# A change to a kernel

A Trainium2 kernel in Tile. Each change is traced through the code before it is run; then its result is given, and at the end why.

## The inputs

From the reference program:

~~~python
kernel_name = 'mk_adj_resnorm_d2_adj_64_15752b'
def setup_inputs(seed: int = 0):
    np.random.seed(seed)
    _w = jnp.asarray
    def _rec_inputs():
        import jax
        import jax.numpy as jnp
        _gk = jax.random.key(seed)
        x = -0.0005207 + 1.001 * jax.random.normal(jax.random.fold_in(_gk, 1), (16, 1024, 64), jnp.float32)
        _w = (1.0 + jnp.arange(1024, dtype=jnp.float32)) ** -0.5
        _w = _w / _w.mean()
        _pij = jnp.clip(0.015625 * _w[:, None] * _w[None, :], 0.0, 1.0)
        _a = jax.random.uniform(jax.random.fold_in(_gk, 2), (1024, 1024)) < _pij
        _a = jnp.logical_or(_a, jnp.swapaxes(_a, -1, -2))
        _a = jnp.logical_or(_a, jnp.eye(1024, dtype=bool))
        _af = _a.astype(jnp.float32)
        _af = _af * jax.random.uniform(jax.random.fold_in(_gk, 3), (1024, 1024), jnp.float32, 0.05, 1)
        adj = _af
        return x, adj
    x, adj = _rec_inputs()
    def _L0_gnn_setup():
        import jax, jax.numpy as jnp
        import numpy as np
        B, N, C_IN, C_OUT = (16, 2048, 64, 64)
        key = jax.random.key(seed)
        ks = jax.random.split(key, 7)
        scale = 1.0 / np.sqrt(C_IN)
        return {'x': jax.random.normal(ks[0], (B, N, C_IN), dtype=jnp.float32), 'adj': jax.random.uniform(ks[1], (N, N), dtype=jnp.float32), 'Wq': jax.random.normal(ks[2], (C_OUT, C_IN), dtype=jnp.float32) * scale, 'bq': jax.random.normal(ks[3], (C_OUT,), dtype=jnp.float32) * scale, 'Wk': jax.random.normal(ks[4], (C_OUT, C_IN), dtype=jnp.float32) * scale, 'bk': jax.random.normal(ks[5], (C_OUT,), dtype=jnp.float32) * scale, 'Wv': jax.random.normal(ks[6], (C_OUT, C_IN), dtype=jnp.float32) * scale}
    _L0_gnn_all = _L0_gnn_setup()
    _L0_gnn_in = {k: v for k, v in _L0_gnn_all.items() if k in ('Wq', 'bq', 'Wk', 'bk', 'Wv', )}
    del _L0_gnn_all
    def _L1_gnn_setup():
        import jax, jax.numpy as jnp
        import numpy as np
        B, N, IN_SIZE, K, OUT = (32, 2048, 64, 2, 64)
        NUM_MATRICES = 2 * K + 1
        key = jax.random.key(seed)
        k1, k2, k3, k4 = jax.random.split(key, 4)
        inputs_and_state = jax.random.normal(k1, (B, N, IN_SIZE), dtype=jnp.float32)
        support0 = jax.random.uniform(k2, (N, N), dtype=jnp.float32) / N
        support1 = jax.random.uniform(k3, (N, N), dtype=jnp.float32) / N
        fan_in, fan_out = (IN_SIZE * NUM_MATRICES, OUT)
        std = 1.414 * np.sqrt(2.0 / (fan_in + fan_out))
        weight = jax.random.normal(k4, (fan_in, fan_out), dtype=jnp.float32) * std
        bias = jnp.zeros((OUT,), dtype=jnp.float32)
        return {'inputs_and_state': inputs_and_state, 'support0': support0, 'support1': support1, 'weight': weight, 'bias': bias}
    _L1_gnn_all = _L1_gnn_setup()
    _L1_gnn_in = {k: v for k, v in _L1_gnn_all.items() if k in ('weight', 'bias', )}
    del _L1_gnn_all
    return {
        "x": x,
        "adj": adj,
        "L0_gnn_Wq": _L0_gnn_in["Wq"],
        "L0_gnn_bq": _L0_gnn_in["bq"],
        "L0_gnn_Wk": _L0_gnn_in["Wk"],
        "L0_gnn_bk": _L0_gnn_in["bk"],
        "L0_gnn_Wv": _L0_gnn_in["Wv"],
        "L1_gnn_weight": _L1_gnn_in["weight"],
        "L1_gnn_bias": _L1_gnn_in["bias"],
    }
~~~

## The kernel

This version passes the check below. Parts that the changes do not touch are left out, as marked.

~~~python
from contextlib import ExitStack
import concourse.bass as bass
import concourse.tile as tile
from concourse import mybir
from concourse.bass import ts
from concourse.masks import make_identity
from concourse._compat import with_exitstack
FP = mybir.dt.float32
AF = mybir.ActivationFunctionType
ALU = mybir.AluOpType
AX = mybir.AxisListType
@with_exitstack
def gnn_kernel(
    ctx: ExitStack,
    tc: tile.TileContext,
    x: bass.AP,
    adjT: bass.AP,
    wqT: bass.AP,
    bq: bass.AP,
    wkT: bass.AP,
    bk: bass.AP,
    wvT: bass.AP,
# ... lines 23 to 25 left out
):
    nc = tc.nc
    N, B, C = out.shape
    P = 128
    K8 = N // P
    NP = B // 2
    HP = NP // 2
    H = 512
    G = 16
    EPS = 1e-5
    WARM = 7
    assert 2 * C == P and N == 2 * H and B * C == 2 * H and 2 * K8 == G and B == G
    const = ctx.enter_context(tc.tile_pool(name="const", bufs=1))
    big = ctx.enter_context(tc.tile_pool(name="big", bufs=1))
    small = ctx.enter_context(tc.tile_pool(name="small", bufs=4))
    att = ctx.enter_context(tc.tile_pool(name="att", bufs=2))
    psum = ExitStack()
    pf, pacc, psc = (
        to.enter_context(tc.tile_pool(name=name, bufs=bufs, space=bass.MemoryType.PSUM))
        for to, name, bufs in ((ctx, "pf", 2), (ctx, "pacc", 1), (psum, "psc", 2))
    )
    dram = ctx.enter_context(tc.tile_pool(name="dram", bufs=2, space=bass.MemoryType.DRAM))
    ctx.enter_context(tc.manual_schedule())
    half = [slice(j * C, (j + 1) * C) for j in range(2)]
    def f_tile(name):
        return pf.tile([P, H], FP, tag="f", name=name)
    def sc_tile(name):
        return psc.tile([P, N], FP, tag="sc", name=name)
    xs = big.tile([P, NP, K8, P], FP, tag="xs", name="xs")
    aT = big.tile([P, K8, N], FP, tag="aT", name="aT")
    g2 = const.tile([P, P], FP, tag="g2", name="g2")
    nc.vector.memset(g2, 0.0)
    early = att.tile([P, N], FP, tag="oT", name="early", bufs=1)
    wqk = early[0:C, 0:128].rearrange("p (s c) -> p s c", s=2)
    w1s = early[:, 256:576].rearrange("p (s c) -> p s c", s=5)
    wv2 = const.tile([P, P], FP, tag="wv2", name="wv2")
    nc.vector.memset(wv2, 0.0)
    bks = const.tile([C, 1], FP, tag="bks", name="bks")
    b1r = const.tile([1, C], FP, tag="b1r", name="b1r")
    a_in = adjT.rearrange("(k p) i -> p k i", p=P)
    x_in = x.rearrange("p q k b c -> p q k (b c)")
    def load_x(pairs, ks):
        nc.sync.dma_start(xs[:, pairs, ks], x_in[:, pairs, ks])
    def load_a(ks, r):
        nc.sync.dma_start(aT[:, ks, ts(r, H)], a_in[:, ks, ts(r, H)])
    first = slice(0, 2)
# ... lines 72 to 91 left out
    for _ in range(WARM):
        nc.tensor.matmul(idle[:, 0:P], g2, g2, start=True, stop=True)
    ident = const.tile([P, P], FP, tag="ident", name="ident")
    make_identity(nc, ident)
    expo = const.tile([P, G], FP, tag="expo", name="expo")
    nc.vector.memset(expo, -0.5)
    ones = const.tile([1, P], FP, tag="ones", name="ones")
    nc.vector.memset(ones, 1.0)
    def centred(w):
        rows, n, _ = w.shape
        s = small.tile([P, n], FP, tag="cs", name="cs")
        nc.vector.tensor_reduce(s[0:rows], w, AX.X, ALU.add)
        nc.vector.scalar_tensor_tensor(
            w, s[0:rows, :, None].to_broadcast([rows, n, C]), -1.0 / C, w, op0=ALU.mult, op1=ALU.add
        )
    w3 = const.tile([P, 3, C], FP, tag="w3", name="w3")
    w24 = const.tile([P, C], FP, tag="w24", name="w24")
    def value_weights():
        for j in range(2):
            centred(wv2[half[j], None, half[j]])
    def mix_weights():
        nc.vector.tensor_add(w24, w1s[:, 2], w1s[:, 4])
        nc.vector.tensor_scalar(w3[:, 0], w24, 2.0, None, op0=ALU.mult)
        nc.vector.tensor_add(w3[:, 1], w1s[:, 1], w1s[:, 3])
        nc.vector.tensor_sub(w3[:, 2], w1s[:, 0], w24)
        for j in range(2):
            nc.vector.tensor_add(w3[half[j], 2], w3[half[j], 2], ident[half[j], half[j]])
        centred(w3)
    UY = big.tile([P, K8, 2 * H], FP, tag="uy", name="UY")
    XB = big.tile([P, K8, 2 * H], FP, tag="xb", name="XB")
    K4 = K8 // 2
    Q = H // 2
    S = big.tile([P, 3, K4, H], FP, tag="s", name="S")
    def a_block(r, c):
        return aT[:, K4 * c : K4 * (c + 1), H * r : H * (r + 1)]
    SIDE = {
        1: a_block(0, 0), 2: a_block(0, 1), 3: S[:, 2], 4: a_block(1, 1),
        5: S[:, 0], 6: S[:, 1], 7: a_block(1, 0),
    }
    def sums_of_adj(*which):
        for n in which:
            out, x, y, op = {
                3: (SIDE[7], SIDE[1], SIDE[7], ALU.subtract),
                2: (SIDE[6], SIDE[4], SIDE[7], ALU.subtract),
                1: (SIDE[5], SIDE[6], SIDE[1], ALU.add),
                4: (SIDE[3], SIDE[2], SIDE[6], ALU.subtract),
            }[n]
            nc.vector.tensor_tensor(out, x, y, op)
    def quarter(big_tile, h, r, c):
        t = big_tile[:, K4 * r : K4 * (r + 1), h * H + c * Q : h * H + (c + 1) * Q]
        return t.rearrange("p k (q f) -> p q k f", q=2)
    def x_quarter(h, r, c):
        q = HP * h + 2 * c
        return xs[:, q : q + 2, K4 * r : K4 * (r + 1)]
    def into(big_tile, h):
        def d(r, c, group):
            i = K4 * r + group[0]
            t = big_tile[:, i : i + len(group), h * H + c * Q : h * H + (c + 1) * Q]
            return t.rearrange("p g (q f) -> p g q f", q=2)
        return d
    def into_x(h):
        def d(r, c, group):
            q, i = HP * h + 2 * c, K4 * r + group[0]
            return xs[:, q : q + 2, i : i + len(group)].rearrange("p q g f -> p g q f")
        return d
    def place(t):
        return t.rearrange("p (k q f) -> p q k f", k=K4, q=2)
    FIRST = {
        1: "u=", 2: "00=", 4: "10=", 6: "10+p u+p", 7: "10+p 11=", 5: "11+p u+p", 3: "01=",
    }
    SECOND = {
        1: "u=", 2: "00=", 6: "u+p", 7: "10= 11=", 4: "10+p", 5: "11+p u+p", 3: "01=",
    }
    THIRD = {
# ... lines 166 to 168 left out
    class Hop:
        def __init__(self, b, d, t, u, todo):
            self.b, self.d, self.u, self.todo = b, d, u, todo
            self.side = {1: b(0, 0), 2: b(1, 0), 3: b(1, 1), 4: t[3], 5: t[0], 6: t[1], 7: t[2]}
        def sums(self, *which):
            b, s = self.b, self.side
            for n in which:
                out, x, y = {
                    1: (s[5], b(0, 1), b(0, 0)), 2: (s[6], b(1, 1), s[5]),
                    3: (s[7], s[6], b(0, 0)), 4: (s[4], b(1, 0), s[6]),
                }[n]
                nc.vector.tensor_tensor(out, x, y, ALU.subtract)
        def unit(self, po, n, i, k, split, start):
            for t in range(2 if split else 1):
                w = C if split else P
                j = i * P + t * w
                nc.tensor.matmul(
                    po[t * w : (t + 1) * w], SIDE[n][:, k, j : j + w], self.side[n][:, :, k, :],
                    start=start, stop=True, skip_group_check=True,
                )
        def product(self, po, n, group, split, first=True):
            for g, i in enumerate(group):
                for k in range(K4):
                    self.unit(po[:, ts(g, Q)], n, i, k, split, first and g % 2 == 0 and k == 0)
        def evict(self, po, n, group, copy=nc.vector.tensor_copy):
            po = po[:, 0 : len(group) * Q].rearrange("p (g q f) -> p g q f", q=2, f=P)
            u = self.u[:, group[0] : group[-1] + 1].rearrange("p g (q f) -> p g q f", q=2)
            for op in self.todo[n].split():
                if op == "u=":
                    copy(u, po)
                elif op == "u+p":
                    nc.vector.tensor_tensor(u, po, u, ALU.add)
                else:
                    d = self.d(int(op[0]), int(op[1]), group)
                    x, y = {"=": (po, u), "+p": (po, d), "+u": (u, d)}[op[2:]]
                    nc.vector.tensor_tensor(d, x, y, ALU.add)
    A4 = P // 32
    XT, GT, ACC, PU, OT, SQ, RSTD, X0T, XM = ({} for _ in range(9))
    def by_block(t):
        return t.rearrange("c (k a n) -> c a k n", k=K8, a=A4)
    def by_place(t):
        return t.rearrange("c (a k n) -> c a k n", k=K8, a=A4)
    def rows(p):
        return xs[:, p].rearrange("p k (b c) -> p (k b) c", b=2)
    def xT(p):
        if p not in XT:
            XT[p] = att.tile([P, N], FP, tag="xT", name="xT")
        return XT[p]
    def first_xT(b):
        pt = f_tile("pt")
        for k in range(4):
            nc.tensor.transpose(pt[:, ts(k, P)], xs[:, 0, 4 * b + k], ident)
        return lambda: nc.scalar.activation(
            by_place(xT(0))[:, :, 4 * b : 4 * b + 4],
            pt.rearrange("c (k a n) -> c a k n", k=4, a=A4), AF.Copy,
        )
    def transposed(p, dst):
        t = att.tile([P, N], FP, tag="t", name="blocks", bufs=1)
        nc.vector.transpose(
            t.rearrange("p (b k n) -> p k b n", b=A4, k=K8),
            xs[:, p].rearrange("p k (b n) -> p k b n", b=A4),
        )
        d = dram.tile([P, N], FP, tag="d", name="d")
        nc.sync.dma_start(d, t)
        for b in range(A4):
            nc.sync.dma_start(
                dst[32 * b : 32 * b + 32].rearrange("c (a w) -> c a w", a=A4),
                d.rearrange("(a c) (b w) -> b c a w", a=A4, b=A4)[b],
            )
    def project(p):
        GT[p] = att.tile([P, N], FP, tag="GT", name="GT")
        pq = [f_tile(f"pq{j}") for j in range(2)]
        for b in range(2):
            for j in range(2):
                nc.tensor.matmul(
                    pq[j][half[b]], g2[half[j], half[j]], xT(p)[half[j], ts(b, H)],
                    start=True, stop=True,
                )
        def evict():
            for j in range(2):
                for b in range(2):
                    g = by_block(GT[p])[half[j], 2 * b : 2 * b + 2]
                    q = pq[j][half[b]].rearrange("c (a k n) -> c a k n", a=2, k=K8)
                    if j == 0:
                        nc.vector.tensor_scalar(g, q, gb[half[b]], None, op0=ALU.add)
                    else:
                        nc.scalar.activation(g, q, AF.Identity, bias=gb[half[b]])
        return evict
    def means(p):
        XM[p] = small.tile([P, G], FP, tag="xm", name="xm", bufs=NP)
        nc.vector.tensor_reduce(XM[p], rows(p), AX.X, ALU.add)
        nc.vector.tensor_scalar(XM[p], XM[p], 1.0 / C, None, op0=ALU.mult)
    def centre(p):
        nc.vector.tensor_tensor(
            rows(p), rows(p), XM[p][:, :, None].to_broadcast([P, G, C]), ALU.subtract
        )
    def scores(p, m):
        sc = [sc_tile(f"sc{j}") for j in range(2)]
        for h in range(2):
            for j in range(2):
                nc.tensor.matmul(
                    sc[j][:, ts(h, H)], GT[p][half[j], ts(m, P)], xT(p)[half[j], ts(h, H)],
                    start=True, stop=True,
                )
        return sc
    def exps(p, m, sc):
        sm = small.tile([P, 2], FP, tag="es", name="es")
        es = []
        for j in range(2):
            nm = small.tile([P, 1], FP, tag="nm", name="nm")
            nc.vector.tensor_reduce(nm, sc[j], AX.X, ALU.max, negate=True)
            e = att.tile([P, N], FP, tag="e", name="e", bufs=4)
            nc.scalar.activation(e, sc[j], AF.Exp, bias=nm, accum_out=sm[:, j : j + 1])
            es.append(e)
        PU[p, m] = (es, sm)
    def scaled(p, m):
        es, sm = PU[p, m]
        ri = small.tile([P, 2], FP, tag="ri", name="ri")
        nc.vector.reciprocal(ri, sm)
        us = small.tile([P, 2, C], FP, tag="us", name="us")
        nc.vector.tensor_tensor(
            us, UY[:, m, ts(p, P)].rearrange("p (j c) -> p j c", j=2),
            ri[:, :, None].to_broadcast([P, 2, C]), ALU.mult,
        )
        PU[p, m] = (es, us)
    def weighted(p, m):
        if m == 0:
            ACC[p] = pacc.tile([P, N], FP, tag="acc", name="acc")
        es, us = PU.pop((p, m))
        for h in range(2):
            for j in range(2):
                nc.tensor.matmul(
                    ACC[p][half[j], ts(h, H)], us[:, j], es[j][:, ts(h, H)],
                    start=(m == 0), stop=(m == K8 - 1),
                )
    def attended(p):
        OT[p] = att.tile([P, N], FP, tag="oT", name="oT", bufs=1)
        nc.scalar.activation(by_block(OT[p]), by_place(ACC.pop(p)), AF.Copy)
    def values(p, po=None):
        po = po or [f_tile(f"po{j}") for j in range(2)]
        for k in range(K8):
            for t in range(2):
                for j in range(2):
                    n = k * P + t * C
                    nc.tensor.matmul(
                        po[j][half[t], ts(k, C)], OT[p][half[j], n : n + C], wv2[half[j], half[j]],
                        start=True, stop=True,
                    )
        def add(j):
            r = xs[:, p, :, half[j]]
            nc.vector.tensor_add(r, po[j].rearrange("p (k c) -> p k c", c=C), r)
        return [lambda j=j: add(j) for j in range(2)]
    def inv_std(sq, n):
        var = small.tile([P, n], FP, tag="var", name="var")
        rows_ = var.rearrange("p (s r) -> p s r", s=sq.shape[1]) if len(sq.shape) == 4 else var
        nc.vector.tensor_reduce(rows_, sq, AX.X, ALU.add)
        nc.vector.tensor_scalar(var, var, EPS, None, op0=ALU.add)
        rstd = small.tile([P, n], FP, tag="rstd", name="rstd", bufs=8)
        nc.gpsimd.tensor_tensor(rstd, var, expo[:, 0:n], ALU.pow)
        return rstd
    def squared(p):
        SQ[p] = att.tile([P, G, C], FP, tag="t", name="sq", bufs=1)
        nc.scalar.activation(SQ[p], rows(p), AF.Square, scale=C**-0.5)
    def spread(p):
        RSTD[p] = inv_std(SQ.pop(p), G)
    def normed(p):
        rstd = RSTD.pop(p)[:, :, None].to_broadcast([P, G, C])
        nc.vector.tensor_tensor(rows(p), rows(p), rstd, ALU.mult)
    def x0T(p):
        X0T[p] = att.tile([P, N], FP, tag="oT", name="x0T", bufs=1)
        transposed(p, X0T[p])
    def x0T_in_order(p):
        t = att.tile([P, N], FP, tag="o", name="x0T_k", bufs=1)
        nc.scalar.activation(by_block(t), by_place(X0T[p]), AF.Copy)
        X0T[p] = t
    def mix(p, kk, pm=None):
        pm = pm or [f_tile(f"pm{j}") for j in range(2)]
        pm = [t.rearrange("p (s k c) -> p s k c", s=4, k=2) for t in pm]
        for k in range(2):
            for j in range(2):
                nc.tensor.matmul(
                    pm[j][:, 0:3, k], X0T[p][half[j], ts(kk + k, P)], w3[half[j]],
                    start=True, stop=True,
                )
        def part(dst, j):
            return dst[:, kk : kk + 2, p * P + j * C : p * P + (j + 1) * C]
        def by_scalar():
            for j in range(2):
                nc.scalar.activation(part(UY, j), pm[j][:, 0], AF.Copy)
                nc.scalar.activation(part(XB, j), pm[j][:, 1], AF.Copy)
        def by_vector():
            for j in range(2):
                nc.vector.tensor_tensor(
                    xs[:, p, kk : kk + 2, half[j]], pm[j][:, 2],
                    bias[:, None, :].to_broadcast([P, 2, C]), ALU.add,
                )
        return by_scalar, by_vector
    u = att.tile([P, K4, Q], FP, tag="u", name="u", bufs=1)
    ONE = [(i,) for i in range(K4)]
    ALL = tuple(range(K4))
    t = [quarter(XB, 0, r, c) for r, c in ((0, 1), (0, 0), (1, 0), (1, 1))]
    hop_0 = Hop(lambda r, c: x_quarter(0, r, c), into(UY, 0), t, u, FIRST)
    t = [quarter(XB, 1, r, c) for r in range(2) for c in range(2)]
    hop_1 = Hop(lambda r, c: x_quarter(1, r, c), into(UY, 1), t, u, SECOND)
    def stream(n, places):
        for k in range(K4):
            for i in range(K4):
                hop_0.unit(places[i], n, i, k, False, k == 0 and i % 2 == 0)
# ... lines 377 to 398 left out
    gb = const.tile([P, 1], FP, tag="gb", name="gb")
    nc.vector.tensor_copy(gb, pg[:, C : C + 1])
    bias = const.tile([P, C], FP, tag="bias", name="bias")
    nc.vector.tensor_copy(bias, pg[:, P : P + C])
    hop_0.evict(pu[1], 2, ALL)
    sums_of_adj(3)
    pv = pacc.tile([P, N], FP, tag="acc", name="pv")
    hop_0.product(pv, 4, (0, 1), False)
    project(0)()
    sums_of_adj(2)
    hop_0.product(pv[:, H:], 4, (2, 3), False)
    hop_0.evict(pv, 4, ALL)
    sc = scores(0, 0)
    exps(0, 0, sc)
    y = [[quarter(UY, 0, r, c) for c in range(2)] for r in range(2)]
    hop_z = Hop(lambda r, c: y[r][c], into(XB, 0), (y[0][1], y[1][1], y[0][0], y[1][0]), u, THIRD)
    runs = []
    for hop, orders in (
        (hop_0, (((6, 7), ONE), ((5, 3), ONE))),
        (hop_1, (((1, 2), ONE), ((6, 7, 4), ONE), ((5, 3), ONE))),
        (hop_z, (((1, 2), ONE), ((5, 3), ONE), ((6, 7, 4), ONE))),
    ):
        runs += [(hop, n, g) for order, groups in orders for g in groups for n in order]
    more = {(0, 1), (0, 3), (HP + 1, 3), (HP + 2, 3), (NP - 1, 2), (NP - 1, 3)}
    ahead, behind_all = {}, {
        (0, 0): [lambda: transposed(1, xT(1))], (0, 3): [value_weights], (0, 4): [mix_weights],
        (1, 0): [lambda: hop_1.sums(1)], (1, 5): [lambda: hop_1.sums(2)],
        (2, 0): [lambda: hop_1.sums(4)],
        (HP + 2, 5): [lambda: hop_z.sums(2)], (HP + 2, 6): [lambda: hop_z.sums(3)],
        (HP + 2, 7): [lambda: hop_z.sums(4)],
    }
    ahead.update({
        (0, 1): [lambda: sums_of_adj(1)], (0, 2): [lambda: sums_of_adj(4)],
        (2, 0): [lambda: hop_1.sums(3)], (HP + 1, 4): [lambda: hop_z.sums(1)],
    })
    def later(step, do, p):
        behind_all.setdefault(step, []).append(lambda: do(p))
    for p in range(NP):
        later((p, 4 if p else 5), means, p)
        later((p, 6) if p != HP + 2 else (p + 1, 0), centre, p)
        if p + 1 < NP:
            later((p + 1, 1), spread, p)
            later((p + 1, 2), normed, p)
            later((p + 1, 3), x0T, p)
        if p + 2 < NP:
            later((p, 7), lambda p: transposed(p, xT(p)), p + 2)
    mix_of = {(p, m): (p - 1, 2 * (m - 5)) for p in range(1, NP) for m in (5, 6, 7)}
    mix_of.update({(p, 1): (p - 2, K8 - 2) for p in range(2, NP)})
    for m in (6, 7):
        del mix_of[NP - 1, m]
    def run():
        hop, n, group = runs.pop(0)
        po = f_tile(f"p{n}")
        hop.product(po, n, group, True)
        return lambda: hop.evict(po, n, group)
    late, late_too = [run() for _ in range(2)], []
    for p in range(NP):
        q = p - 1
        for m in range(K8):
            nxt = (p, m + 1) if m + 1 < K8 else (p + 1, 0)
            if nxt[0] < NP:
                sc = scores(*nxt)
            scaled(p, m)
            for evict in late:
                evict()
            late = []
            for do in ahead.get((p, m), ()):
                do()
            if m == 1 and p:
                squared(q)
            if m == 5 and p:
                x0T_in_order(q)
            behind = late_too + [run()]
            late_too = []
            weighted(p, m)
            if nxt[0] < NP:
                exps(*nxt, sc)
            for evict in behind:
                evict()
            for do in behind_all.get((p, m), ()):
                do()
            if m == K8 - 1:
                attended(p)
            if (p, m) in more:
                (late_too if m == 1 else late).append(run())
            if m == 0 and p:
                late += values(q)
            if m == 2 and p + 1 < NP:
                late.append(project(p + 1))
            if (p, m) in mix_of:
                late += mix(*mix_of[p, m])
    assert not runs
    for evict in late:
        evict()
    STEPS = (1, 2, 7, 5, 6, 4, 3)
    CHAIN = {6: 1, 3: 5, 4: 7}
    TO = {1: ("00",), 2: ("00",), 5: ("11",), 6: ("01", "10", "11"), 7: ("11",), 3: ("01",), 4: ("10",)}
    FRESH = {(1, "00"), (7, "11"), (6, "01"), (6, "10")}
    q = NP - 1
    for_pool, for_vector = [], []
    def behind(pool=2, vector=1):
        for _ in range(min(vector, len(for_vector))):
            for_vector.pop(0)()
        for _ in range(min(pool, len(for_pool))):
            for_pool.pop(0)()
    def product(po, a, b, start):
        for g in range(2):
            for k in range(a.shape[1]):
                nc.tensor.matmul(
                    po[:, ts(g, b.shape[1] * P)], a[:, k, ts(g, P)], b[:, :, k, :],
                    start=start and g == 0 and k == 0, stop=True, skip_group_check=True,
                )
    def step(po, n, a, b, d, fresh=False, to=TO):
        product(po, a, b, n not in CHAIN)
        n_q = b.shape[1]
        src = po[:, 0 : 2 * n_q * P].rearrange("p (g q f) -> p g q f", q=n_q, f=P)
        for to in to[n]:
# ... lines 516 to 522 left out
    hop_z = Hop(lambda r, c: y1[r][c], None, t, None, None)
    d_z = into(XB, 1)
    held = {}
    TO_Z = {**TO, 5: ("11", "01"), 7: ("11", "10")}
    def z_step(n, g, **kw):
        step(
            held[CHAIN.get(n, n), g], n, SIDE[n][:, :, ts(g, 2 * P)], hop_z.side[n],
            lambda r, c: d_z(r, c, (2 * g, 2 * g + 1)), to=TO_Z,
        )
        behind(**kw)
    def z_block(r, c):
        return XB[:, K4 * r : K4 * (r + 1), ts(c, H)]
    T_F = [UY[:, K4 * r : K4 * (r + 1), ts(c, H)] for r in range(2) for c in range(2)]
    B_F = {
# ... lines 537 to 539 left out
    def sum_of_z(n, k):
        x, y = {
            1: (z_block(0, 1), z_block(0, 0)), 2: (z_block(1, 1), T_F[0]),
            3: (T_F[1], z_block(0, 0)), 4: (z_block(1, 0), T_F[1]),
        }[n]
        x, y, o = (t[:, 2 * k : 2 * k + 2] for t in (x, y, T_F[n - 1]))
        nc.vector.tensor_tensor(o, x, y, ALU.subtract)
    def tiles(*tags):
        return [
            att.tile([P, N], FP, tag=tag, name=f"in_{tag}", bufs={"e": 4, "xT": 2, "GT": 2}.get(tag, 1))
            for tag in tags
        ]
    def blocks_of(t, n):
        return [
            t_[:, ts(j, 2 * n)].rearrange("p (k f) -> p k f", k=2)
            for t_ in t for j in range(N // (2 * n))
        ]
    class Inner:
        def __init__(self, n, b, sa, tb):
            a = {(r, c): SIDE[n][:, 2 * c : 2 * c + 2, ts(r, Q)] for r in range(2) for c in range(2)}
            b = {(r, c): b(r, c) for r in range(2) for c in range(2)}
            self.a = {1: a[0, 0], 2: a[0, 1], 3: sa[3], 4: a[1, 1], 5: sa[0], 6: sa[1], 7: sa[2]}
            self.b = {1: b[0, 0], 2: b[1, 0], 3: b[1, 1], 4: tb[3], 5: tb[0], 6: tb[1], 7: tb[2]}
            sub, add = ALU.subtract, ALU.add
            self.of_a = (
                (sa[2], a[0, 0], a[1, 0], sub), (sa[1], a[1, 1], sa[2], sub),
                (sa[0], sa[1], a[0, 0], add), (sa[3], a[0, 1], sa[1], sub),
            )
            self.of_b = (
                (tb[0], b[0, 1], b[0, 0], sub), (tb[1], b[1, 1], tb[0], sub),
                (tb[2], tb[1], b[0, 0], sub), (tb[3], b[1, 0], tb[1], sub),
            )
        @staticmethod
        def sums(which, engine=nc.gpsimd):
            return [lambda x=x: engine.tensor_tensor(*x) for x in which]
        def step(self, n, four_banks, d, fresh=False):
            i = {1: 0, 2: 1, 7: 2, 5: 3}[CHAIN.get(n, n)]
            b = self.b[n].rearrange("p k (q f) -> p q k f", f=P)
            step(four_banks[i], n, self.a[n], b, d, fresh)
    def of_full(n, tags):
        t = tiles(*tags)
        return Inner(
            n, lambda r, c: B_F[n][:, 2 * r : 2 * r + 2, ts(c, Q)],
            blocks_of(t[:2], Q), blocks_of(t[2:], Q),
        )
    def of_z(n, sa, tb):
        return Inner(n, lambda r, c: hop_z.side[n][:, c, 2 * r : 2 * r + 2], sa, tb)
    def in_z(r, c):
        def d(r_, c_):
            k, f = K4 * r + 2 * r_, H + Q * c + P * c_
            return XB[:, k : k + 2, f : f + P].rearrange("p g (q f) -> p g q f", q=1)
        return d
    def own(c):
        t = [att.tile([P, 2, K4, P], FP, tag="e", name=f"own{c}", bufs=4) for c in range(2)]
        return t, lambda r, c: t[c][:, :, 2 * r : 2 * r + 2].rearrange("p q g f -> p g q f")
    def in_x(r, c):
        def d(r_, c_):
            p, k = HP * c + 2 * c_, K4 * r + 2 * r_
            return xs[:, p : p + 2, k : k + 2].rearrange("p q g f -> p g q f")
        return d
    def added(t, r, c):
        def do(j):
            p = HP * c + 2 * j
            nc.gpsimd.dma_start(xs[:, p : p + 2, K4 * r : K4 * (r + 1)], t[j], accum_op=ALU.add)
        return [lambda j=j: do(j) for j in range(2)]
    count = [0]
    class Norm:
        def __init__(self, k, nk, p, n, fast=True):
            self.k, self.nk, self.p, self.n, self.fast = k, nk, p, n, fast
        def square(self):
# ... lines 610 to 617 left out
        def variance(self):
            self.rstd = inv_std(self.sq, self.nk * 2 * self.n)
# ... lines 620 to 637 left out
    W = SIDE[1].rearrange("p k (q f) -> p k q f", f=P)
    def d_w(r, c):
        return W[:, 2 * r : 2 * r + 2, 2 * c : 2 * c + 2]
    def add_w(c, i):
        x_ = xs[:, HP * c : HP * (c + 1), K4 + i : K4 + i + 2]
        w_ = W[:, i : i + 2].rearrange("p k q f -> p q k f")
        nc.vector.tensor_tensor(x_, w_, x_, ALU.add)
    psum.close()
    pw = ctx.enter_context(tc.tile_pool(name="pw", bufs=4, space=bass.MemoryType.PSUM))
    w = [pw.tile([P, H], FP, tag="w", name=f"w{i}") for i in range(4)]
    wide = pacc.tile([P, N], FP, tag="acc", name="wide")
    held.update({
        (1, 0): wide[:, 0:H], (1, 1): wide[:, H:], (2, 0): w[0], (2, 1): w[3],
        (5, 0): w[1], (5, 1): w[0], (7, 0): w[3], (7, 1): w[2],
    })
    X, Y = ("xT", "xT", "GT", "GT"), ("o", "t", "oT", "u")
    one = of_full(1, X)
    (a3, a2, a1, a4), of_b = one.of_a, one.of_b
    for_vector += one.sums((a3, *of_b[:3], a2, a1, of_b[3], a4), nc.vector)
    for evict in mix(q - 1, 2):
        evict()
    z_step(2, 0, vector=2)
    for evict in values(q, w[1:3]):
        evict()
    squared(q)
    z_step(1, 0, vector=2)
    for evict in mix(q - 1, K8 - 4):
        evict()
    spread(q)
    z_step(2, 1, vector=2)
    for evict in mix(q - 1, K8 - 2):
        evict()
    normed(q)
    x0T(q)
    for do in for_vector:
        do()
    for_vector.clear()
    U, d_u = own(0)
    for i, n in enumerate(STEPS):
        one.step(n, w, d_u, True)
        behind()
        if i == 4:
            x0T_in_order(q)
    for kk, banks in (0, None), (2, (w[1], w[0])):
        for evict in mix(q, kk, banks):
            evict()
    hop_z.sums(1)
    V, d_v = own(1)
    t = [v.rearrange("p q k f -> p (q k f)") for v in V]
    z3 = of_z(
        3, blocks_of(t, Q),
        [SIDE[1][:, k, 0:Q].rearrange("p (k f) -> p k f", k=2) for k in range(K4)],
    )
    t = tiles(*X[:3])
    z4 = of_z(4, blocks_of(t[:2], Q), blocks_of(t[2:], P))
    for do in added(U, 0, 0) + z3.sums(z3.of_a) + z4.sums(z4.of_a):
        do()
    z_step(1, 1)
    for evict in mix(q, K8 - 4):
        evict()
    z_step(5, 0)
    for evict in mix(q, K8 - 2):
        evict()
    hop_z.sums(2)
    z_step(5, 1)
    hop_z.sums(3, 4)
    two = of_full(2, Y)
    for do in (
        z3.sums(z3.of_b) + z4.sums(z4.of_b) + two.sums(two.of_a) + two.sums(two.of_b)
    ):
        do()
# ... lines 709 to 711 left out
    turn = [f_tile(f"w{i}") for i in (4, 5)] + [w[i] for i in (1, 0, 3, 2)]
    def next_banks(n):
        b = turn[:n]
        turn[:] = turn[n:] + b
        return b
# ... lines 717 to 760 left out
        po = next_banks(1)[0][:, 0 : cols.stop - cols.start]
# ... lines 762 to 770 left out
    late = [Norm(k, 2, HP, HP, fast) for k, fast in ((4, False), (6, False), (0, True), (2, True))]
# ... lines 772 to 774 left out
    for do in added(U, 1, 0):
# ... lines 776 to 805 left out
_OUTS = [((1024, 16, 64), "float32")]
def kernel(**inputs):
# ... lines 808 to 826 left out
    arrays, args = {}, []
    for name, v in laid.items():
        v = _np.ascontiguousarray(v)
        arrays[f"in_{name}_dram"] = v
        args.append(nc.dram_tensor(f"in_{name}_dram", v.shape, _mybir.dt.from_np(v.dtype), kind="ExternalInput").ap())
    for i, (shape, dtype) in enumerate(_OUTS):
        dt = _mybir.dt.from_np(_np.dtype(dtype))
        args.append(nc.dram_tensor(f"out_{i}_dram", shape, dt, kind="ExternalOutput").ap())
# ... lines 835 to 840 left out
~~~

## The check

Each version is built for the chip and then run in the instruction-level simulator with its race detector on. The run must end, and the outputs must be finite and agree with the reference within bounds. A version can fail by a data race, a semaphore race, a deadlock, NaN or inf, wrong values, a read of memory that it has not written, or a refusal by the build. The simulator fills memory that was never written with NaN and refuses most reads of bytes that still belong to an earlier tile. Tile gives a tile its slot at its first write; tiles of one tag take their slots in the order in which the code first writes them, while other ready work may be reordered; a deadlock over slots is found when the kernel is built. The race detector takes semaphore waits and drains, with what follows from them, as order. Queue order serves between TensorE's matmuls and transposes, except in the row-tile case below; on another engine it does not order a compute instruction's write after an earlier compute instruction's read, whatever the distance. It also counts as data races, when nothing orders them, two engines on one PSUM bank and 32-partition quadrant, reads included; two matmuls from different row tiles of one tiling mode into one bank and quadrant; and two Pool instructions in which different Q7 cores both read or both write the same 16 partitions, the cores being counted from each operand's start partition. A wait on an engine's compute instruction covers its earlier compute instructions. Most reads of SBUF or PSUM bytes last written under another tensor's name are refused, padding included.

## Change 1, to the kernel above

~~~diff
--- before.py
+++ after.py
@@ -42,13 +42,19 @@
     psum = ExitStack()
     pf, pacc, psc = (
         to.enter_context(tc.tile_pool(name=name, bufs=bufs, space=bass.MemoryType.PSUM))
-        for to, name, bufs in ((ctx, "pf", 2), (ctx, "pacc", 1), (psum, "psc", 2))
+        for to, name, bufs in ((ctx, "pf", 1), (ctx, "pacc", 1), (psum, "psc", 2))
     )
     dram = ctx.enter_context(tc.tile_pool(name="dram", bufs=2, space=bass.MemoryType.DRAM))
     ctx.enter_context(tc.manual_schedule())
     half = [slice(j * C, (j + 1) * C) for j in range(2)]
+    f_last = [1]
+    def next_tag():
+        f_last[0] = 1 - f_last[0]
+        return f"f{f_last[0]}"
     def f_tile(name):
-        return pf.tile([P, H], FP, tag="f", name=name)
+        return pf.tile([P, H], FP, tag=next_tag(), name=name)
+    def f_other(name):
+        return pf.tile([P, H], FP, tag=f"f{1 - f_last[0]}", name=name)
     def sc_tile(name):
         return psc.tile([P, N], FP, tag="sc", name=name)
     xs = big.tile([P, NP, K8, P], FP, tag="xs", name="xs")
@@ -186,6 +192,18 @@
                     po[t * w : (t + 1) * w], SIDE[n][:, k, j : j + w], self.side[n][:, :, k, :],
                     start=start, stop=True, skip_group_check=True,
                 )
+        def quadrants(self, po, n, i, t, ks):
+            made = []
+            for k in ks:
+                made += [
+                    nc.tensor.matmul(
+                        po[half[c]], SIDE[n][half[t], k, i * P + c * C : i * P + (c + 1) * C],
+                        self.side[n][half[t], :, k, :],
+                        start=t == 0 and k == 0, stop=True, skip_group_check=True,
+                    )
+                    for c in range(2)
+                ]
+            return made
         def product(self, po, n, group, split, first=True):
             for g, i in enumerate(group):
                 for k in range(K4):
@@ -235,25 +253,27 @@
                 dst[32 * b : 32 * b + 32].rearrange("c (a w) -> c a w", a=A4),
                 d.rearrange("(a c) (b w) -> b c a w", a=A4, b=A4)[b],
             )
-    def project(p):
-        GT[p] = att.tile([P, N], FP, tag="GT", name="GT")
-        pq = [f_tile(f"pq{j}") for j in range(2)]
+    def project(p, j, pq):
+        if j == 0:
+            GT[p] = att.tile([P, N], FP, tag="GT", name="GT")
         for b in range(2):
-            for j in range(2):
-                nc.tensor.matmul(
-                    pq[j][half[b]], g2[half[j], half[j]], xT(p)[half[j], ts(b, H)],
-                    start=True, stop=True,
-                )
-        def evict():
-            for j in range(2):
-                for b in range(2):
-                    g = by_block(GT[p])[half[j], 2 * b : 2 * b + 2]
-                    q = pq[j][half[b]].rearrange("c (a k n) -> c a k n", a=2, k=K8)
-                    if j == 0:
-                        nc.vector.tensor_scalar(g, q, gb[half[b]], None, op0=ALU.add)
-                    else:
-                        nc.scalar.activation(g, q, AF.Identity, bias=gb[half[b]])
-        return evict
+            nc.tensor.matmul(
+                pq[half[b]], g2[half[j], half[j]], xT(p)[half[j], ts(b, H)], start=True, stop=True
+            )
+        def by_scalar():
+            for b in range(2):
+                put(nc.scalar, b)
+        def by_vector():
+            for b in range(2):
+                put(nc.vector, b)
+        def put(engine, b):
+            g = by_block(GT[p])[half[j], 2 * b : 2 * b + 2]
+            q = pq[half[b]].rearrange("c (a k n) -> c a k n", a=2, k=K8)
+            if engine is nc.vector:
+                nc.vector.tensor_scalar(g, q, gb[half[b]], None, op0=ALU.add)
+            else:
+                nc.scalar.activation(g, q, AF.Identity, bias=gb[half[b]])
+        return (None, by_vector) if j == 0 else (by_scalar, None)
     def means(p):
         XM[p] = small.tile([P, G], FP, tag="xm", name="xm", bufs=NP)
         nc.vector.tensor_reduce(XM[p], rows(p), AX.X, ALU.add)
@@ -262,25 +282,21 @@
         nc.vector.tensor_tensor(
             rows(p), rows(p), XM[p][:, :, None].to_broadcast([P, G, C]), ALU.subtract
         )
-    def scores(p, m):
-        sc = [sc_tile(f"sc{j}") for j in range(2)]
-        for h in range(2):
-            for j in range(2):
-                nc.tensor.matmul(
-                    sc[j][:, ts(h, H)], GT[p][half[j], ts(m, P)], xT(p)[half[j], ts(h, H)],
-                    start=True, stop=True,
-                )
-        return sc
-    def exps(p, m, sc):
-        sm = small.tile([P, 2], FP, tag="es", name="es")
-        es = []
-        for j in range(2):
-            nm = small.tile([P, 1], FP, tag="nm", name="nm")
-            nc.vector.tensor_reduce(nm, sc[j], AX.X, ALU.max, negate=True)
-            e = att.tile([P, N], FP, tag="e", name="e", bufs=4)
-            nc.scalar.activation(e, sc[j], AF.Exp, bias=nm, accum_out=sm[:, j : j + 1])
-            es.append(e)
-        PU[p, m] = (es, sm)
+    def scores(sc, p, m, j, h):
+        for c in range(2):
+            nc.tensor.matmul(
+                sc[half[c], ts(h, H)], GT[p][half[j], m * P + c * C : m * P + (c + 1) * C],
+                xT(p)[half[j], ts(h, H)], start=True, stop=True,
+            )
+    def exps(p, m, j, sc):
+        if j == 0:
+            PU[p, m] = ([], small.tile([P, 2], FP, tag="es", name="es"))
+        es, sm = PU[p, m]
+        nm = small.tile([P, 1], FP, tag="nm", name="nm")
+        nc.vector.tensor_reduce(nm, sc, AX.X, ALU.max, negate=True)
+        e = att.tile([P, N], FP, tag="e", name="e", bufs=4)
+        nc.scalar.activation(e, sc, AF.Exp, bias=nm, accum_out=sm[:, j : j + 1])
+        es.append(e)
     def scaled(p, m):
         es, sm = PU[p, m]
         ri = small.tile([P, 2], FP, tag="ri", name="ri")
@@ -291,33 +307,36 @@
             ri[:, :, None].to_broadcast([P, 2, C]), ALU.mult,
         )
         PU[p, m] = (es, us)
-    def weighted(p, m):
-        if m == 0:
+    def weighted(p, m, t, h):
+        if (m, t, h) == (0, 0, 0):
             ACC[p] = pacc.tile([P, N], FP, tag="acc", name="acc")
-        es, us = PU.pop((p, m))
-        for h in range(2):
-            for j in range(2):
-                nc.tensor.matmul(
-                    ACC[p][half[j], ts(h, H)], us[:, j], es[j][:, ts(h, H)],
-                    start=(m == 0), stop=(m == K8 - 1),
-                )
+        es, us = PU[p, m]
+        made = [
+            nc.tensor.matmul(
+                ACC[p][half[j], ts(h, H)], us[half[t], j], es[j][half[t], ts(h, H)],
+                start=m == 0 and t == 0, stop=m == K8 - 1, skip_group_check=True,
+            )
+            for j in range(2)
+        ]
+        if h == 0 and (t or m):
+            behind_mark(made, sum_mark.pop())
+        if h == 1 and not (t and m == K8 - 1):
+            sum_mark.append(passed(made))
     def attended(p):
         OT[p] = att.tile([P, N], FP, tag="oT", name="oT", bufs=1)
         nc.scalar.activation(by_block(OT[p]), by_place(ACC.pop(p)), AF.Copy)
-    def values(p, po=None):
-        po = po or [f_tile(f"po{j}") for j in range(2)]
+    def values(p, j, po):
         for k in range(K8):
             for t in range(2):
-                for j in range(2):
-                    n = k * P + t * C
-                    nc.tensor.matmul(
-                        po[j][half[t], ts(k, C)], OT[p][half[j], n : n + C], wv2[half[j], half[j]],
-                        start=True, stop=True,
-                    )
-        def add(j):
+                n = k * P + t * C
+                nc.tensor.matmul(
+                    po[half[t], ts(k, C)], OT[p][half[j], n : n + C], wv2[half[j], half[j]],
+                    start=True, stop=True,
+                )
+        def add():
             r = xs[:, p, :, half[j]]
-            nc.vector.tensor_add(r, po[j].rearrange("p (k c) -> p k c", c=C), r)
-        return [lambda j=j: add(j) for j in range(2)]
+            nc.vector.tensor_add(r, po.rearrange("p (k c) -> p k c", c=C), r)
+        return None, add
     def inv_std(sq, n):
         var = small.tile([P, n], FP, tag="var", name="var")
         rows_ = var.rearrange("p (s r) -> p s r", s=sq.shape[1]) if len(sq.shape) == 4 else var
@@ -341,28 +360,30 @@
         t = att.tile([P, N], FP, tag="o", name="x0T_k", bufs=1)
         nc.scalar.activation(by_block(t), by_place(X0T[p]), AF.Copy)
         X0T[p] = t
-    def mix(p, kk, pm=None):
-        pm = pm or [f_tile(f"pm{j}") for j in range(2)]
-        pm = [t.rearrange("p (s k c) -> p s k c", s=4, k=2) for t in pm]
+    def mix(p, kk, j, pm):
+        pm = pm.rearrange("p (s k c) -> p s k c", s=4, k=2)
         for k in range(2):
-            for j in range(2):
+            for c in range(2):
+                n = (kk + k) * P + c * C
                 nc.tensor.matmul(
-                    pm[j][:, 0:3, k], X0T[p][half[j], ts(kk + k, P)], w3[half[j]],
+                    pm[half[c], 0:3, k], X0T[p][half[j], n : n + C], w3[half[j]],
                     start=True, stop=True,
                 )
-        def part(dst, j):
+        def part(dst):
             return dst[:, kk : kk + 2, p * P + j * C : p * P + (j + 1) * C]
         def by_scalar():
-            for j in range(2):
-                nc.scalar.activation(part(UY, j), pm[j][:, 0], AF.Copy)
-                nc.scalar.activation(part(XB, j), pm[j][:, 1], AF.Copy)
+            nc.scalar.activation(part(UY), pm[:, 0], AF.Copy)
+            nc.scalar.activation(part(XB), pm[:, 1], AF.Copy)
         def by_vector():
-            for j in range(2):
-                nc.vector.tensor_tensor(
-                    xs[:, p, kk : kk + 2, half[j]], pm[j][:, 2],
-                    bias[:, None, :].to_broadcast([P, 2, C]), ALU.add,
-                )
+            nc.vector.tensor_tensor(
+                xs[:, p, kk : kk + 2, half[j]], pm[:, 2],
+                bias[:, None, :].to_broadcast([P, 2, C]), ALU.add,
+            )
         return by_scalar, by_vector
+    def both(what, *args, banks=None):
+        banks = banks or [f_tile(f"both{j}") for j in range(2)]
+        evict = [what(*args, j, banks[j]) for j in range(2)]
+        return [do for turn in zip(*evict) for do in turn if do]
     u = att.tile([P, K4, Q], FP, tag="u", name="u", bufs=1)
     ONE = [(i,) for i in range(K4)]
     ALL = tuple(range(K4))
@@ -404,92 +425,167 @@
     sums_of_adj(3)
     pv = pacc.tile([P, N], FP, tag="acc", name="pv")
     hop_0.product(pv, 4, (0, 1), False)
-    project(0)()
+    for do in both(project, 0):
+        do()
     sums_of_adj(2)
     hop_0.product(pv[:, H:], 4, (2, 3), False)
     hop_0.evict(pv, 4, ALL)
-    sc = scores(0, 0)
-    exps(0, 0, sc)
+    sc = [sc_tile(f"sc{j}") for j in range(2)]
+    for h in range(2):
+        for j in range(2):
+            scores(sc[j], 0, 0, j, h)
+    for j in range(2):
+        exps(0, 0, j, sc[j])
     y = [[quarter(UY, 0, r, c) for c in range(2)] for r in range(2)]
     hop_z = Hop(lambda r, c: y[r][c], into(XB, 0), (y[0][1], y[1][1], y[0][0], y[1][0]), u, THIRD)
     runs = []
     for hop, orders in (
         (hop_0, (((6, 7), ONE), ((5, 3), ONE))),
         (hop_1, (((1, 2), ONE), ((6, 7, 4), ONE), ((5, 3), ONE))),
-        (hop_z, (((1, 2), ONE), ((5, 3), ONE), ((6, 7, 4), ONE))),
+        (hop_z, (((1, 2), ONE), ((3,), ONE), ((5,), ONE), ((6, 7, 4), ONE))),
     ):
         runs += [(hop, n, g) for order, groups in orders for g in groups for n in order]
-    more = {(0, 1), (0, 3), (HP + 1, 3), (HP + 2, 3), (NP - 1, 2), (NP - 1, 3)}
-    ahead, behind_all = {}, {
-        (0, 0): [lambda: transposed(1, xT(1))], (0, 3): [value_weights], (0, 4): [mix_weights],
-        (1, 0): [lambda: hop_1.sums(1)], (1, 5): [lambda: hop_1.sums(2)],
-        (2, 0): [lambda: hop_1.sums(4)],
-        (HP + 2, 5): [lambda: hop_z.sums(2)], (HP + 2, 6): [lambda: hop_z.sums(3)],
-        (HP + 2, 7): [lambda: hop_z.sums(4)],
-    }
-    ahead.update({
-        (0, 1): [lambda: sums_of_adj(1)], (0, 2): [lambda: sums_of_adj(4)],
-        (2, 0): [lambda: hop_1.sums(3)], (HP + 1, 4): [lambda: hop_z.sums(1)],
-    })
-    def later(step, do, p):
-        behind_all.setdefault(step, []).append(lambda: do(p))
+    two_runs = {(0, 1), (0, 2), (1, 0), (HP, 5), (HP + 1, 5), (HP + 1, 6)}
+    first_gap, second_gap = {}, {}
+    def at(gap, step, do, *args):
+        gap.setdefault(step, []).append(lambda: do(*args))
+    at(second_gap, (0, 0), lambda: transposed(1, xT(1)))
+    at(first_gap, (0, 1), sums_of_adj, 1)
+    at(first_gap, (0, 2), sums_of_adj, 4)
+    at(second_gap, (0, 3), value_weights)
+    at(second_gap, (0, 5), mix_weights)
+    for step, n in ((1, 0), 1), ((1, 1), 2), ((1, 6), 4), ((2, 1), 3):
+        at(second_gap, step, hop_1.sums, n)
+    for step, n in ((HP + 1, 1), 1), ((HP + 2, 0), 2), ((HP + 2, 1), 3), ((HP + 2, 5), 4):
+        at(second_gap, step, hop_z.sums, n)
     for p in range(NP):
-        later((p, 4 if p else 5), means, p)
-        later((p, 6) if p != HP + 2 else (p + 1, 0), centre, p)
+        at(second_gap, (p, 5 if p != HP + 2 else 6), means, p)
+        if p in (HP + 1, NP - 1):
+            at(second_gap, (p, 6), centre, p)
+        else:
+            at(first_gap, (p + 1, 0), centre, p)
         if p + 1 < NP:
-            later((p + 1, 1), spread, p)
-            later((p + 1, 2), normed, p)
-            later((p + 1, 3), x0T, p)
+            at(second_gap, (p + 1, 2), spread, p)
+            at(second_gap, (p + 1, 3), normed, p)
+            at(first_gap, (p + 1, 4), x0T, p)
         if p + 2 < NP:
-            later((p, 7), lambda p: transposed(p, xT(p)), p + 2)
-    mix_of = {(p, m): (p - 1, 2 * (m - 5)) for p in range(1, NP) for m in (5, 6, 7)}
-    mix_of.update({(p, 1): (p - 2, K8 - 2) for p in range(2, NP)})
-    for m in (6, 7):
-        del mix_of[NP - 1, m]
-    def run():
+            at(second_gap, (p, 7), lambda p: transposed(p, xT(p)), p + 2)
+    small_of = {(p, 1): (values, p - 1) for p in range(1, NP)}
+    small_of.update({(p, 4): (project, p + 1) for p in range(NP - 1)})
+    for p in range(NP - 2):
+        for i, step in enumerate(((p + 1, 7), (p + 2, 0), (p + 2, 2), (p + 2, 3))):
+            small_of[step] = (mix, p, 2 * i)
+    SYNC = mybir.DependencyInfo(mybir.DependencyClass.Sync, mybir.DependencyReason.DATA)
+    sum_mark = []
+    def passed(made):
+        mark = nc.sync.nop(nofuse=True)
+        for i in made:
+            tc.add_manual_dep(mark.ins, i.ins.name, SYNC)
+        return mark
+    def behind_mark(made, mark):
+        for i in made:
+            tc.add_manual_dep(i.ins, mark.ins.name, SYNC)
+    class Run:
+        def __init__(self):
+            self.hop, self.n, self.group = runs.pop(0)
+            self.po = f_tile(f"p{self.n}")
+        def part(self, t, i):
+            made = self.hop.quadrants(self.po[:, 0:Q], self.n, self.group[0], t, (2 * i, 2 * i + 1))
+            if t == 0 and i == 1:
+                self.mark = passed(made[-2:])
+            if t == 1 and i == 0:
+                behind_mark(made[:2], self.mark)
+        def evict(self):
+            self.hop.evict(self.po[:, 0:Q], self.n, self.group)
+    def whole_run():
         hop, n, group = runs.pop(0)
         po = f_tile(f"p{n}")
         hop.product(po, n, group, True)
         return lambda: hop.evict(po, n, group)
-    late, late_too = [run() for _ in range(2)], []
+    late = [whole_run() for _ in range(2)]
+    tail, before = None, None
     for p in range(NP):
         q = p - 1
         for m in range(K8):
+            if (p, m) == (NP - 1, K8 - 1):
+                break
             nxt = (p, m + 1) if m + 1 < K8 else (p + 1, 0)
-            if nxt[0] < NP:
-                sc = scores(*nxt)
+            sc = sc_tile("sc0")
+            scores(sc, *nxt, 0, 0)
+            if tail:
+                tail.part(1, 1)
+                tail.evict()
+            scores(sc, *nxt, 0, 1)
+            if before:
+                weighted(*before, 1, 0)
             scaled(p, m)
             for evict in late:
                 evict()
             late = []
-            for do in ahead.get((p, m), ()):
+            if m == 2 and p:
+                squared(q)
+            if m == 6 and p:
+                x0T_in_order(q)
+            todo = [Run() for _ in range(2 if (p, m) in two_runs else 1)]
+            todo[0].part(0, 0)
+            if before:
+                weighted(*before, 1, 1)
+                if m == 0:
+                    attended(q)
+                PU.pop(before)
+            what = small_of.get((p, m))
+            evict = (None, None)
+            if what:
+                evict = what[0](*what[1:], 0, f_other("small0"))
+            sc1 = sc_tile("sc1")
+            scores(sc1, *nxt, 1, 0)
+            if evict[0]:
+                evict[0]()
+            exps(*nxt, 0, sc)
+            if evict[1]:
+                evict[1]()
+            for do in first_gap.get((p, m), ()):
                 do()
-            if m == 1 and p:
-                squared(q)
-            if m == 5 and p:
-                x0T_in_order(q)
-            behind = late_too + [run()]
-            late_too = []
-            weighted(p, m)
-            if nxt[0] < NP:
-                exps(*nxt, sc)
-            for evict in behind:
-                evict()
-            for do in behind_all.get((p, m), ()):
+            todo[0].part(0, 1)
+            scores(sc1, *nxt, 1, 1)
+            exps(*nxt, 1, sc1)
+            for i in range(2):
+                if len(todo) > 1:
+                    todo[1].part(0, i)
+                    if i:
+                        todo[0].part(1, 0)
+            if what:
+                evict = what[0](*what[1:], 1, f_other("small1"))
+                for do in evict:
+                    if do:
+                        do()
+            weighted(p, m, 0, 0)
+            if len(todo) > 1:
+                todo[0].part(1, 1)
+                todo[0].evict()
+            weighted(p, m, 0, 1)
+            todo[-1].part(1, 0)
+            for do in second_gap.get((p, m), ()):
                 do()
-            if m == K8 - 1:
-                attended(p)
-            if (p, m) in more:
-                (late_too if m == 1 else late).append(run())
-            if m == 0 and p:
-                late += values(q)
-            if m == 2 and p + 1 < NP:
-                late.append(project(p + 1))
-            if (p, m) in mix_of:
-                late += mix(*mix_of[p, m])
+            tail, before = todo[-1], (p, m)
+    tail.part(1, 1)
+    tail.evict()
+    scaled(NP - 1, K8 - 1)
+    for h in range(2):
+        weighted(*before, 1, h)
+    evict = whole_run()
+    es, us = PU.pop((NP - 1, K8 - 1))
+    for h in range(2):
+        for j in range(2):
+            made = nc.tensor.matmul(
+                ACC[NP - 1][half[j], ts(h, H)], us[:, j], es[j][:, ts(h, H)],
+                start=False, stop=True, skip_group_check=True,
+            )
+            if sum_mark:
+                behind_mark([made], sum_mark.pop())
+    attended(NP - 1)
+    evict()
     assert not runs
-    for evict in late:
-        evict()
     STEPS = (1, 2, 7, 5, 6, 4, 3)
     CHAIN = {6: 1, 3: 5, 4: 7}
     TO = {1: ("00",), 2: ("00",), 5: ("11",), 6: ("01", "10", "11"), 7: ("11",), 3: ("01",), 4: ("10",)}
@@ -654,18 +750,18 @@
     one = of_full(1, X)
     (a3, a2, a1, a4), of_b = one.of_a, one.of_b
     for_vector += one.sums((a3, *of_b[:3], a2, a1, of_b[3], a4), nc.vector)
-    for evict in mix(q - 1, 2):
+    for evict in both(mix, q - 1, 0) + both(mix, q - 1, 2, banks=w[1:3]):
         evict()
     z_step(2, 0, vector=2)
-    for evict in values(q, w[1:3]):
+    for evict in both(values, q, banks=w[1:3]):
         evict()
     squared(q)
     z_step(1, 0, vector=2)
-    for evict in mix(q - 1, K8 - 4):
+    for evict in both(mix, q - 1, K8 - 4):
         evict()
     spread(q)
     z_step(2, 1, vector=2)
-    for evict in mix(q - 1, K8 - 2):
+    for evict in both(mix, q - 1, K8 - 2):
         evict()
     normed(q)
     x0T(q)
@@ -679,7 +775,7 @@
         if i == 4:
             x0T_in_order(q)
     for kk, banks in (0, None), (2, (w[1], w[0])):
-        for evict in mix(q, kk, banks):
+        for evict in both(mix, q, kk, banks=banks):
             evict()
     hop_z.sums(1)
     V, d_v = own(1)
@@ -693,10 +789,10 @@
     for do in added(U, 0, 0) + z3.sums(z3.of_a) + z4.sums(z4.of_a):
         do()
     z_step(1, 1)
-    for evict in mix(q, K8 - 4):
+    for evict in both(mix, q, K8 - 4):
         evict()
     z_step(5, 0)
-    for evict in mix(q, K8 - 2):
+    for evict in both(mix, q, K8 - 2):
         evict()
     hop_z.sums(2)
     z_step(5, 1)
~~~

### Trace

1. Hunks, in order.
- Pool `pf` goes from one tag with `bufs` 2 to tags `f0`/`f1` with `bufs` 1. `f_tile` alternates the tag. `f_other` takes the tag not last given and does not toggle.
- `Hop.quadrants`: 64×64 matmuls, K rows `half[t]`, output `po[half[c]]`, `start` only at t=0, k=0.
- `project` is split per j, with the bank passed in.
- `scores` is split per (j, h) into 64-column tiles. `exps` is split per j.
- `weighted` is split by row tile t, ordered by `sum_mark` nops on SyncE.
- `values` and `mix` are split per j. `both` pairs them.
- Prologue and main loop: new step tables, `Run`, `passed`, `behind_mark`, a break at (7,7) and an epilogue.
- Tail: `both(...)`, with `mix(q-1, 0)` added.

2. PSUM space. `pf` holds 2 tags × 1 bank, `pacc` 2 banks, `psc` 2 × 2 banks. The total is 8, as before.

3. Run count. The lists give 16 + 28 + 28 = 72. Consumed: 2 whole runs, 63 steps, 6 in `two_runs`, 1 final `whole_run`, which is 72. The assert holds.

4. Slots in a single-run step with a small op. Run A takes tag X, `f_other` gives Y for small0 and small1, and the next step's Run toggles to Y. Y was held by the previous tail, evicted at the top of the step by `tail.part(1, 1); tail.evict()`. small0 is evicted before small1 is written, and small1 is evicted at once. No reader of a slot is traced after the next writer.

5. Slots in two-run steps. `todo[0]`=X, `todo[1]`=Y, so `f_other` would give X, the live tag of `todo[0]`. Does any two-run step have a small op? The `small_of` keys are (p,1) for p≥1, (p,4), (1..6,7), and (2..7, 0/2/3). Against (0,1), (0,2), (1,0), (4,5), (5,5), (5,6) there is no match, since (1,0) would need p+2=1. In the next step X is free (`todo[0].evict()`) and Y is the tail. At (0,0) the two whole runs are evicted through `late` before `part(0, 0)`.

6. `sc` slots. `sc0` of a step reuses the slot of the previous `sc0`, whose `exps(…,0)` was traced in the previous step. `sc1` follows the same pattern. For `e` (bufs 4): e(nxt,0) reuses the slot of e(before,0), last read by `weighted(*before, 1, 1)`, traced before `exps(*nxt, 0, sc)`. No cycle arises.

7. Row tiles in `Run`. Both t write one bank. `passed(made[-2:])` waits on the last two t=0 matmuls, and a wait covers that engine's earlier ones. `behind_mark(made[:2])` holds the first t=1 pair. The remaining t=1 matmuls follow that pair on the TensorE queue under `tc.manual_schedule()`. The Trainium skill, page "TensorE: Matmul & The Clock Gate", states that matmuls start and end in program order. `start` at t=0, k=0 clears bits per column half c, so later parts accumulate. `mark` is set in `part(0, 1)` before any `part(1, 0)`, in both step shapes.

8. Row tiles in `weighted`. The order is (p,0,0,0), then (p,0,0,1) which pushes a mark, then (p,0,1,0) which pops, then (p,0,1,1) which pushes, then (p,1,0,0) which pops. At m=7, t=1, h=1 nothing is pushed, and the next (p+1,0,0,0) does not pop and takes a new `ACC` behind `attended(q)`. In the epilogue (7,6,1,0) pops, (7,6,1,1) pushes, and the first full-K matmul pops. The stack is never empty at a pop. On the chip `stop=True` at t=0 of m=7 changes nothing: the Trainium skill, page "PSUM — Partial Sum Buffer", gives `last_mm` no effect.

9. `scores`, `project`, `values` and `mix` use one row tile j per PSUM tile. small0 (j=0) and small1 (j=1) share a bank, but small1 waits for the release that follows small0's eviction, which itself waited on small0's matmuls. `mix` has ScalarE and VectorE on one tile, serialised by the bank tracking as one tensor.

10. Run timetable, with r the index in `runs`. (0,0)=r2, (0,1)=3,4, (0,2)=5,6, (0,3..7)=7..11, (1,0)=12,13, (1,1)=14, (1,2)=15, (1,3)=16, then r23=(2,2), r24=(2,3), r36=(3,7), r42,43=(4,5), r44=(4,6), r51,52=(5,5), r53,54=(5,6), r56=(6,0), r60=(6,4), r70=(7,6), r71 in the epilogue.

11. `hop_0`. `sums_of_adj(3)` writes SIDE[7] in the prologue. `(1)` writes SIDE[5] at (0,1), first used by r8 at (0,4). `(4)` writes SIDE[3], first used by r9. Both are written in time. `centre(0)` in the first gap of (1,0) and `values(0)` at (1,1) alter `xs[:,0]`. `hop_0` product 3 reads `b(1,1)`, pairs 2–3, until r15, finished at (1,3), and `centre(2)` comes at (3,0). Its t sides in XB half 0 are last read by product 5 (r14, finished at (1,2)), before the first `mix` writes XB at (1,7). The initial `hop_0` sums lie in left-out lines.

12. `hop_1`. Sums 1, 2, 4, 3 fall at (1,0), (1,1), (1,6), (2,1), all before r24 (6), r25 (7) and r26 (4). Product 3 reads pairs 6–7 until r43 at (4,6). Product 1 (pairs 4–5) ends at r22, and `centre(4)` comes at (5,0). `scaled(4,0)` needs quarter 00, done by r23. Quarter 10 (op `10+p`, up to r35) is ready before (4,4). XB half 1 is last read by product 5, r42, at (4,5), and mix(4,0) comes at (5,7).

13. `hop_z` reads `UY` half 0 as written by `mix`. Product 1 reads pairs 0–1, k 0–3, from (4,6). mix(1) ends at (3,3). Product 2 reads k 4–7 of the same pairs. Product 3 reads y11 (pairs 2–3, k 4–7) from r52 at (5,5), and mix(3,6) is at (5,3). `sums(1)` at (5,1) overwrites y01 with y01−y00 and needs mix(3,2), which is at (5,0). Product 5 follows at r56. `sums(2)` at (6,0) overwrites y11, and r55 at (5,7) finishes at the top of (6,0), before the second gap. `sums(3)` at (6,1) overwrites y00 after product 1. `sums(4)` at (6,5) precedes r62 at (6,6). Product 6 starts at (6,4) and product 7 at (6,5). The THIRD table is left out. Does moving all 3s before all 5s break the shared `u`? Each group uses its own slice `u[:, group]`, and per group the order 1, 2, 3, 5, 6, 7, 4 differs from the old 1, 2, 5, 3, 6, 7, 4. If "3" reads a `u` that "5" updates, as in `5: "11+p u+p", 3: "01="`, the values change. The old order of `hop_z` puts 5 before 6, and in FIRST the update of `u` by 6 comes first. In the tail, `CHAIN = {6: 1, 3: 5, 4: 7}` accumulates 3 onto 5 separately from `u`. The printed lines do not decide this.

14. Per-pair chain for pair p: `means` (p,5), `centre` (p+1,0), `attended` (p+1,0), `values` (p+1,1), `squared` and `spread` (p+1,2), `normed` (p+1,3), `x0T` (p+1,4), in order (p+1,6), `mix` from (p+1,7). The `xT(p)` transpose precedes `centre(p)`. `mix` overwrites `UY` of pair p after `scaled(p,7)`. Tag `o` is rewritten at (p+2,6), after the last mix at (p+2,3). Tag `t`: `sq` is read by `spread` before `x0T` writes. Tag `oT`: `early` is last read by `mix_weights` at (0,5), before `attended(0)`. Pair 6 is mixed in the tail with kk 0, 2, 4, 6. `wv2` is centred at (0,3).

15. Forecast. No fault follows from the printed lines. The open point is the 3-before-5 order against the unseen THIRD table, which would show as wrong values. The riskiest new access is a t=1 matmul entering the bank of the t=0 row tile, closed by `behind_mark(made[:2], self.mark)` and the `sum_mark.pop()` in `weighted`. A pass is expected.

Verdict before the run: it passes the check (chance of passing: 62 in 100).

### Result

The version passed the check.

## Why change 1 passed

A near version read memory that it had not written, or went out of bounds:

~~~text
RuntimeError: Attempt to read data for psum tensor p6_1_320 (id: 19) accessed memory that's potentially conflicting with
  - p6_0_292 (line 475, id: 16)
~~~

From that version to this one (the hunks that bear on the fault; one other is left out):

~~~diff
--- before.py
+++ after.py
@@ -194,6 +194,7 @@
                 )
         def quadrants(self, po, n, i, t, ks):
+            made = []
             for k in ks:
-                for c in range(2):
+                made += [
                     nc.tensor.matmul(
                         po[half[c]], SIDE[n][half[t], k, i * P + c * C : i * P + (c + 1) * C],
@@ -201,4 +202,7 @@
                         start=t == 0 and k == 0, stop=True, skip_group_check=True,
                     )
+                    for c in range(2)
+                ]
+            return made
         def product(self, po, n, group, split, first=True):
             for g, i in enumerate(group):
@@ -305,12 +309,18 @@
         PU[p, m] = (es, us)
     def weighted(p, m, t, h):
-        if h == 0:
-            ACC[p] = pacc.tile([P, N], FP, tag="acc", name=f"acc{t}")
+        if (m, t, h) == (0, 0, 0):
+            ACC[p] = pacc.tile([P, N], FP, tag="acc", name="acc")
         es, us = PU[p, m]
-        for j in range(2):
+        made = [
             nc.tensor.matmul(
                 ACC[p][half[j], ts(h, H)], us[half[t], j], es[j][half[t], ts(h, H)],
                 start=m == 0 and t == 0, stop=m == K8 - 1, skip_group_check=True,
             )
+            for j in range(2)
+        ]
+        if h == 0 and (t or m):
+            behind_mark(made, sum_mark.pop())
+        if h == 1 and not (t and m == K8 - 1):
+            sum_mark.append(passed(made))
     def attended(p):
         OT[p] = att.tile([P, N], FP, tag="oT", name="oT", bufs=1)
@@ -466,13 +476,24 @@
         for i, step in enumerate(((p + 1, 7), (p + 2, 0), (p + 2, 2), (p + 2, 3))):
             small_of[step] = (mix, p, 2 * i)
+    SYNC = mybir.DependencyInfo(mybir.DependencyClass.Sync, mybir.DependencyReason.DATA)
+    sum_mark = []
+    def passed(made):
+        mark = nc.sync.nop(nofuse=True)
+        for i in made:
+            tc.add_manual_dep(mark.ins, i.ins.name, SYNC)
+        return mark
+    def behind_mark(made, mark):
+        for i in made:
+            tc.add_manual_dep(i.ins, mark.ins.name, SYNC)
     class Run:
         def __init__(self):
             self.hop, self.n, self.group = runs.pop(0)
-            self.tag = None
+            self.po = f_tile(f"p{self.n}")
         def part(self, t, i):
-            if i == 0:
-                self.tag = self.tag or next_tag()
-                self.po = pf.tile([P, H], FP, tag=self.tag, name=f"p{self.n}_{t}")
-            self.hop.quadrants(self.po[:, 0:Q], self.n, self.group[0], t, (2 * i, 2 * i + 1))
+            made = self.hop.quadrants(self.po[:, 0:Q], self.n, self.group[0], t, (2 * i, 2 * i + 1))
+            if t == 0 and i == 1:
+                self.mark = passed(made[-2:])
+            if t == 1 and i == 0:
+                behind_mark(made[:2], self.mark)
         def evict(self):
             self.hop.evict(self.po[:, 0:Q], self.n, self.group)
~~~

The riskiest place is `Run.part`, where row tile t=1 adds onto the sum that t=0 left in the same bank: `start=t == 0 and k == 0`. This needs two things.

The first is one tile name for the whole sum. The check refuses most reads of bytes last written under another tensor's name. The near version took a fresh tile of the same tag for each t: `pf.tile([P, H], FP, tag=self.tag, name=f"p{self.n}_{t}")`. The bytes under `p6_1` were then still those of `p6_0`, the pair that the message names. Product 6 is the first `Run`. The message names no instruction; the reader is likely the first t=1 matmul. Here `self.po = f_tile(f"p{self.n}")` is taken once per run, and `ACC[p]` only at `(m, t, h) == (0, 0, 0)`.

The second is order across row tiles, which queue order does not give. The Trainium skill, page "PSUM — Partial Sum Buffer", states that software must keep different row tiles off one bank at the same time. `self.mark = passed(made[-2:])` with `behind_mark(made[:2], self.mark)` does that, as `sum_mark` does in `weighted`. A version with one tile and no marks: not run.

That page ties the written-bits to physical PSUM, so the refusal over tile names does not by itself show a fault on a chip (not run).

The trace in hindsight. The forecast was right. Steps 7 and 8 decided it by finding the marks that order t=1 behind t=0. They did not note that the sum stays under one tile name, which the near version lacked.

Step 14 is false for some pairs: "`means` (p,5), `centre` (p+1,0)". `means(6)` is at (6,6), `centre(5)` at (5,6) and `centre(7)` at (7,6). For pair 7 the rest of the chain also differs: `attended(7)` runs after the loop, and `values` through `mix` run in the tail. The count of 72 runs and the timetable of step 10 recount correctly.

Step 11 rested on left-out prologue sums and step 13 on the left-out `THIRD` table. The pass settles step 13's doubt in the simulator: running product 3 before product 5 in `hop_z` gives values within bounds.

To carry over. When one PSUM sum is split over two TensorE row tiles of one tiling mode, check that all its matmuls write the same tile and that a semaphore-carrying dependency or an explicit drain holds the second row tile behind the first. With a fresh tile of the same tag and `bufs` 1, the `start=False` sum rests on bytes of the earlier tile, which the check refuses.
